# A change to a kernel

A Trainium2 kernel in raw Bass. Each change is traced through the code before it is run; then its result is given, and at the end why.

## The inputs

From the reference program:

~~~python
kernel_name = 'mk_macaron_d1_jaxref_r8_d56d55'
_drawn_inputs = setup_inputs
def setup_inputs(seed: int=0):
    np.random.seed(seed)
    _w = jnp.asarray
    def _L0_attn_setup():
        import jax, jax.numpy as jnp
        import numpy as np
        import math
        N_EMBD = 128
        N_HEAD = 16
        BLOCK_SIZE = 128
        B, T = (4, 128)
        key = jax.random.key(seed)
        ks = jax.random.split(key, 7)
        C = N_EMBD
        return {'x': jax.random.normal(ks[0], (B, T, C), dtype=jnp.float32), 'Wqk': jax.random.normal(ks[1], (C, 2 * C), dtype=jnp.float32) * 0.02, 'bqk': jnp.zeros((2 * C,), dtype=jnp.float32), 'Wgate': jax.random.normal(ks[2], (C, N_HEAD), dtype=jnp.float32) * 0.02, 'bgate': jnp.zeros((N_HEAD,), dtype=jnp.float32), 'Wproj': jax.random.normal(ks[3], (C, C), dtype=jnp.float32) * 0.02, 'bproj': jnp.zeros((C,), dtype=jnp.float32)}
    _L0_attn_in = _L0_attn_setup()
    def _L0_ffn_setup():
        import jax, jax.numpy as jnp
        import numpy as np
        B, T, D, E = (4, 128, 128, 8)
        HD = 4 * D
        key = jax.random.key(seed)
        k1, k2, k3, k4 = jax.random.split(key, 4)
        std = 0.5 * D ** (-0.5)
        bound = 3.0 ** 0.5 * std
        x = jax.random.normal(k1, (B, T, D), dtype=jnp.float32)
        router_w = jax.random.normal(k2, (E, D), dtype=jnp.float32) * 0.02
        expert_fc = jax.random.uniform(k3, (E, D, HD), dtype=jnp.float32, minval=-bound, maxval=bound)
        expert_proj = jax.random.normal(k4, (E, D, HD), dtype=jnp.float32) * 0.02
        return {'x': x, 'router_w': router_w, 'expert_fc': expert_fc, 'expert_proj': expert_proj}
    _L0_ffn_in = _L0_ffn_setup()
    _d = {'L0_attn_x': _L0_attn_in['x'], 'L0_attn_Wqk': _L0_attn_in['Wqk'], 'L0_attn_bqk': _L0_attn_in['bqk'], 'L0_attn_Wgate': _L0_attn_in['Wgate'], 'L0_attn_bgate': _L0_attn_in['bgate'], 'L0_attn_Wproj': _L0_attn_in['Wproj'], 'L0_attn_bproj': _L0_attn_in['bproj'], 'L0_ffn_router_w': _L0_ffn_in['router_w'], 'L0_ffn_expert_fc': _L0_ffn_in['expert_fc'], 'L0_ffn_expert_proj': _L0_ffn_in['expert_proj']}
    _x0 = _d['L0_attn_x']
    _d['L0_attn_x'] = jax.random.normal(jax.random.fold_in(jax.random.key(seed), 1), (8, 512, 128), dtype=_x0.dtype)
    del _x0
    return _d
def setup_inputs(seed=0):
    import zlib
    import numpy as np
    out = dict(_drawn_inputs(seed))
    spreads = {'L0_attn_bqk': (0.0, 0.8), 'L0_attn_bgate': (0.0, 0.8), 'L0_attn_bproj': (0.0, 0.1)}
    factors = {'L0_attn_Wqk': 8.0, 'L0_attn_Wgate': 8.0, 'L0_attn_Wproj': 8.0}
    for name, (base, spread) in spreads.items():
        noise = np.random.default_rng([zlib.crc32(name.encode()), seed]).standard_normal(out[name].shape)
        drawn = base * np.exp(spread * noise) if base else spread * noise
        out[name] = jnp.asarray(drawn.astype(out[name].dtype))
    for name, factor in factors.items():
        out[name] = (out[name] * factor).astype(out[name].dtype)
    return out
~~~

## The kernel

This version passes the check below. Parts that the changes do not touch are left out, as marked.

~~~python
import concourse.bass as bass
from concourse import mybir
from contextlib import ExitStack
B, T, C = 8, 512, 128
N_TILES = B * T // 128
N_HEADS, HEAD = 16, 8
WINDOWS = [max(4, 128 // 2 ** h) for h in range(N_HEADS)]
DENSE = 4
LIGHT = N_HEADS - DENSE
LC = LIGHT * HEAD
SHIFTS = 4
E, HID = 8, 512
KT = HID // 128
SEG = ((slice(0, 18), slice(18, N_TILES)), (slice(0, 20), slice(20, N_TILES)))
SEG_TILES = [[s.stop - s.start for s in segs] for segs in SEG]
# ... lines 16 to 19 left out
SCALE = HEAD ** -0.5
# ... lines 21 to 26 left out
GL = LK + LC
QKG = GL + N_HEADS
UNITS = 7
RG = 2
GROUPS = N_TILES // RG
X_IN = (slice(0, 2), slice(2, 10), slice(10, 18), slice(18, N_TILES))
LN1 = (slice(0, 8), slice(8, 18), slice(18, 25), slice(25, N_TILES))
LN2 = (slice(0, 8), slice(8, 16), slice(16, N_TILES))
LN_TILES = max(s.stop - s.start for s in LN2)
OUT_BANK = (2, 6)
ROW = 2 * C + 1
# ... lines 38 to 52 stand in the diff
    _at += _w
CONST_COLS = _at
SOON = CONST_AT["mask_first"][0]
def macaron(nc, x_in, w_qkg, b_qkg, w_q4, w_k4, b_q4, b_k4, w_proj, b_proj, w_router, w_fc, w_out, consts, out):
    f32, bf16, i32, u32 = mybir.dt.float32, mybir.dt.bfloat16, mybir.dt.int32, mybir.dt.uint32
    ALU, ACT, AX = mybir.AluOpType, mybir.ActivationFunctionType, mybir.AxisListType
    ds = bass.ds
    ctx = ExitStack()
    with ctx:
        def sb(name, shape, dt=f32):
            return ctx.enter_context(nc.sbuf_tensor(name, shape, dt))
        def sem(name):
# ... lines 65 to 72 stand in the diff
        yg = late[:, 0:N_TILES * C].rearrange("p (n c) -> p n c", c=C)
        P = late[:, N_TILES * C:].rearrange("p (u s k) -> p u s k", u=2, k=128)
        xid = late[:, 0:NB * (C + 1)].rearrange("p (n c) -> p n c", c=C + 1)
        sq = sb("sq", [128, LN_TILES, C])
        rowsum = sb("rowsum", [128, N_TILES])
        var = sb("var", [128, N_TILES])
        rstd = sb("rstd", [128, N_TILES])
# ... lines 80 to 83 left out
        wqkg = sb("wqkg", [128, QKG])
        bqkg = sb("bqkg", [128, QKG])
        wq4 = sb("wq4", [128, 128])
        wk4 = sb("wk4", [128, 128])
        bq4 = sb("bq4", [128, DENSE])
        bk4 = sb("bk4", [128, 1])
        wproj = sb("wproj", [128, C])
        bproj = sb("bproj", [128, C])
        wr = sb("wr", [128, E])
# ... lines 93 to 99 stand in the diff
        ident = const("ident")
        top = sb("top", [128, MOST])
        top2 = sb("top2", [128, MOST])
        tied = sb("tied", [128, MOST, E])
        hot = sb("hot", [128, E * MOST])
# ... lines 105 to 122 left out
        slot = sb("slot", [128, N_TILES], i32)
# ... lines 124 to 129 left out
        xs = sb("xs", [128, 2, C])
        xT = sb("xT", [128, 2, 128])
        fcb = sb("fcb", [128, 2, HID])
        hT = sb("hT", [128, 2, KT, 128])
        ys = sb("ys", [128, 2, C])
# ... lines 135 to 144 stand in the diff
        same = (early_same, late_same)
        qkg = sb("qkg", [128, 2, 4, QKG])
        ks = sb("ks", [128, 2, SHIFTS, 4, LC])
        ks4 = sb("ks4", [128, 2, SHIFTS, 4, HEAD])
        prod = sb("prod", [128, SHIFTS, 4, LC])
# ... lines 150 to 152 left out
        sc = sb("sc", [128, 4, LIGHT, 8])
        scm = sb("scm", [128, 8 * 4 * LIGHT])
        pl = sb("pl", [128, 8 * 4 * LIGHT])
        pl4 = pl[:, :].rearrange("p (t h s) -> p t h s", s=8, t=4)
        osh = sb("osh", [128, 4, LC])
        nmax = sb("nmax", [128, 4, DENSE])
        PT = sb("PT", [128, 2, SLOTS, 128])
# ... lines 160 to 164 left out
        lmax, gmax, o4 = small["lmax"], small["gmax"], small["o4"]
        den = small["den"].rearrange("p (t h) -> p t h", t=4)
        rc = small["rc"].rearrange("p (t h) -> p t h", t=4)
        fac_l = small["fac_l"].rearrange("p (t h) -> p t h", t=4)
        fac_d = sb("fac_d", [128, 4, DENSE])
        gated = fcb[:, 0, :].rearrange("p (t c) -> p t c", t=4)
        gT = fcb[:, 1, :]
# ... lines 172 to 201 left out
        rt_T_s = sem("route_transposes_copied")
# ... lines 203 to 225 left out
        y_s = sem("block_output_copied")
        bias_s = sem("output_bias_added")
        bq_s = sem("query_bias_scaled")
# ... lines 229 to 231 left out
        q_s = sem("dense_queries_ready")
        k_s = sem("dense_keys_ready")
        qkT_s = sem("dense_qk_copied")
        qkg_p_s = sem("qkg_ready")
        qkg_s = sem("qkg_biased")
        kw_s = sem("keys_written")
        ks_s = [sem(f"shifted_keys_loaded{n}") for n in range(2)]
        v_side_s = [sem(f"side_values_loaded{n}") for n in range(2)]
        s_s = sem("dense_scores_ready")
        nmax_s = sem("dense_max_ready")
        p_s = sem("dense_probs_ready")
        pt_s = sem("dense_probs_transposed")
        ptc_s = sem("dense_probs_copied")
        pv_s = sem("dense_outputs_ready")
        lprod_s = sem("light_products_ready")
        lsc_s = sem("light_scores_ready")
# ... lines 248 to 251 left out
        gated_s = sem("gated_ready")
        gp_s = sem("gated_transposed")
        gT_s = sem("gated_copied")
        proj_s = sem("projection_ready")
# ... lines 256 to 264 stand in the diff
            return sum(SEG_TILES[g][h] for g in range(f + 1)) - (0 if h else FIRST)
        def probs_after(i, n):
            return 16 * i + 4 + 2 * n
        def by_expert(a, k):
            return a[:, 0:E * k].rearrange("p (e t) -> p e t", e=E)
        def batch(i):
            return slice(4 * i, 4 * i + 4)
# ... lines 272 to 276 left out
            cuts = sorted({lo, hi, *(c for a in alone for c in (a, a + 1) if lo <= c <= hi)})
            return list(zip(cuts, cuts[1:]))
        def ahead(i, n, k):
            i, n = i + (n + k) // UNITS, (n + k) % UNITS
# ... lines 281 to 289 stand in the diff
        def normalise_batch(eng, i):
            eng.wait_ge(root_s, len(SEG[0]) + [4 * i < tiles.stop for tiles in LN2].index(True))
            if i:
                eng.wait_ge(a_px_s, i)
# ... lines 294 to 305 left out
        def light_parts(eng, i, u):
# ... lines 307 to 310 left out
            for s in range(SHIFTS):
                ins = eng.tensor_tensor(part[:, :, :, s].rearrange("p t (h d) -> p (t h) d", d=HEAD),
                                        ks[:, u, s, :, :].rearrange("p t (h d) -> p (t h) d", d=HEAD),
                                        pl4[:, :, :, SHIFTS + s].rearrange("p t h -> p (t h)").unsqueeze(2).to_broadcast(
                                            [128, 4 * LIGHT, HEAD]), ALU.mult)
# ... lines 316 to 322 left out
        def _(sp):
# ... lines 324 to 334 left out
            for dst, src in ((wqkg, w_qkg), (bqkg, b_qkg.to_broadcast([128, QKG - DENSE]))):
# ... lines 336 to 338 left out
                sp.dma_start(dst[:, LK:QKG], src[:, LC + DENSE * HEAD:QKG - DENSE]).then_inc(att_w_s, 16)
            for dst, src in ((wq4, w_q4), (wk4, w_k4), (bq4, b_q4), (bk4, b_k4), (wproj, w_proj)):
# ... lines 341 to 350 left out
            def store(f, j, v):
                if f:
                    return
                sp.wait_ge(y_s, 2 * j + v + 1)
# ... lines 355 to 382 left out
            def keys(i, u):
                sp.wait_ge(qkg_s, 2 * i + 2)
# ... lines 385 to 395 left out
                for h in range(1, DENSE):
                    sp.dma_start(v_side[SIDE[h]:SIDE[h] + PREV[h], u, :, (h - 1) * HV:(h - 1) * HV + HEAD],
                                 qkg[128 - PREV[h]:128, u, 0:3, DK + h * HV:DK + h * HV + HEAD]
# ... lines 399 to 409 left out
            sp.wait_ge(out_s, 16 * RUN)
        @block.gpsimd
        def _(pool):
# ... lines 413 to 424 left out
            for w, last in ((wqkg, 0.0), (bqkg, 1.0)):
                pool.memset(w[:, DK:LK].rearrange("p (h d) -> p h d", d=HV)[:, :, HEAD:HV], last).then_inc(cleared_s, 1)
            pool.wait_ge(cleared_s, 14)
            for h in range(1, DENSE):
                if h > 1:
                    pool.wait_ge(ones_s, h - 1)
                pool.memset(v_side[SIDE[h]:SIDE[h] + PREV[h], :, :, h * HV - 1:h * HV], 1.0).then_inc(ones_s, 1)
# ... lines 432 to 441 left out
            def put_out(blocks):
                for b in blocks:
                    pool.wait_ge(y_s, RUN + b + 1)
# ... lines 445 to 447 left out
            def gather(h, lo, hi):
                for v in range(2):
                    pool.wait_ge(st_s[v], 16 * ((min(NBS[0][h], RUN) + 1 - v) // 2))
                for t in range(lo, hi):
                    pool.indirect_dma_start(
                        out=yg[:, t, :], out_offset=None, in_=y_d[0:min(NBS[0][h], RUN) * 128, :],
# ... lines 454 to 493 left out
            for k in range(3):
                scatter(0, 0, slice(6 * k, 6 * k + 6), k + 1)
# ... lines 496 to 500 left out
            gather(1, SEG[0][1].start, N_TILES)
# ... lines 502 to 504 left out
            scatter(1, 0, slice(0, 6), 8)
            light_parts(pool, B - 1, (B - 1) % 2)
            scatter(1, 0, slice(6, 16), 8)
# ... lines 508 to 512 left out
            put_out(range(RUN))
        @block.scalar
        def _(act):
# ... lines 516 to 518 left out
            def normalise_rows(r, t0, t1):
                act.wait_ge(*r)
                for t in range(t0, t1):
                    ins = act.activation(xn[:, t, :], xn[:, t, :], ACT.Copy, scale=rstd[:, t:t + 1])
# ... lines 523 to 528 left out
            def square_sums(n, tiles):
                act.wait_ge(mean_s, n - 5)
                act.wait_ge(var_s, n)
                for t in range(tiles.start, tiles.stop):
                    ins = act.activation(sq[:, t - tiles.start, :], x[:, t, :], ACT.Square, bias=rowsum[:, t:t + 1],
                                         accum_out=var[:, t:t + 1])
                ins.then_inc(var_s, 1)
            def route_copy(f, g, banks):
                m = GROUPS * f + g
# ... lines 538 to 540 left out
                act.activation(rT[:, m % 2, :], bank[banks[g % 2]][:, 0:RG * 128], ACT.Copy).then_inc(rt_T_s, 1)
            def route_copy_batch(q, b):
                act.wait_ge(rt_px_s, GROUPS + q + 1)
                act.wait_ge(logit_s, GROUPS + q)
                act.activation(rT[:, :, :].rearrange("p u c -> p (u c)"), bank[b][:, :], ACT.Copy).then_inc(rt_T_s, 1)
            def copy_rows(f, j, v):
                if v == 0:
                    act.wait_ge(px_s, j + (NP * f + 1))
                act.activation(xT[:, v, :], bank[5][:, v * 128:(v + 1) * 128], ACT.Copy).then_inc(xT_s, 1)
# ... lines 550 to 552 left out
            def copy_weights(v):
                e = act.snap(its_expert[v], min_val=0, max_val=E - 1)
                act.activation(fcb[:, v, :], fc[:, ds(e, 1), :].rearrange("p e h -> p (e h)"), ACT.Copy)
            def squares_of(f, j, v):
                act.wait_ge(r_s, 2 * j + (RUN * f + v + 1))
                block_h = hT[:, v, :, :].rearrange("p k c -> p (k c)")
                act.activation(block_h, block_h, ACT.Square).then_inc(hT_s, 1)
            def ffn_step(f, j, left=2):
# ... lines 561 to 563 left out
                act.wait_ge(h_s, 2 * j + (RUN * f + 1))
# ... lines 565 to 569 left out
                act.wait_ge(h_s, 2 * j + (RUN * f + 2))
# ... lines 571 to 594 left out
                        ffn_step(f, lo)
                ffn_step(f, NP - 2, left=1)
                for w in late_work:
                    w()
                ffn_step(f, NP - 1, left=0)
# ... lines 600 to 613 stand in the diff
                    act.wait_ge(pt_s, UNITS * i)
# ... lines 615 to 621 stand in the diff
                        a0, w = a0 + w - 128, 128
                    act.activation(rows[:, to - w:to], s[:, a0:a0 + w], ACT.Exp, bias=nmax[:, t, h:h + 1]).then_inc(p_s, 1)
            def copy_probs(i, n):
                t = (n + 1) // 2
                act.wait_ge(pt_s, UNITS * i + n + 1)
# ... lines 627 to 629 left out
                act.activation(PT[:, t % 2, k.start:k.stop, :].rearrange("p s q -> p (s q)"),
                               bank[3][:, 0:128 * len(k)], ACT.Copy).then_inc(ptc_s, 1)
            def light_probs(i):
                act.wait_ge(lsc_s, i + 1)
                act.activation(pl[:, :], scm[:, :], ACT.Exp, scale=SCALE).then_inc(lp_s, 1)
            def gates(i):
                act.wait_ge(gl_s, i + 1)
# ... lines 637 to 643 stand in the diff
                    light_probs(i)
                if nxt:
                    dense_probs(*nxt)
                copy_probs(i, n)
                if i + 1 < B:
# ... lines 649 to 658 stand in the diff
                        gates(i + 1)
                if n == 5 and i + 1 < B:
                    light_probs(i)
                if n == 4 and i:
                    copy_gated(i - 1)
# ... lines 664 to 668 left out
            act.activation(centring, ident, ACT.Copy, bias=-1.0 / C).then_inc(centring_s, 1)
            act.wait_ge(wc_px_s, 1)
            act.activation(wrc[:, :], bank[2][:, 0:E], ACT.Copy).then_inc(wrc_s, 1)
            for g in range(GROUPS):
# ... lines 673 to 683 left out
            act.activation(identb[:, :], ident, ACT.Copy).then_inc(masks_s, 1)
            a, b_ = CONST_AT["mask_first"][0], CONST_AT["mask_rest"][1]
            act.activation(maskb[:, :], cst[:, a:b_], ACT.Copy).then_inc(masks_s, 1)
            normalise_rows((rstd_s, 1), SEG[0][1].start, N_TILES)
            act.wait_ge(expert_s, 1)
# ... lines 689 to 698 stand in the diff
            for i in range(B):
                for n in range(UNITS):
                    slot_of(i, n)
            copy_gated(B - 1)
            square_sums(13, batch(B - 2))
            route_copy_batch(B - 2, 3)
            act.wait_ge(expert_s, 3)
            ffn(1, {
                    SEG_TILES[1][0] // 2 - 2: [lambda: act.wait_ge(expert_s, 4)]},
                before=[lambda: route_copy_batch(B - 1, 7), lambda: square_sums(14, batch(B - 1))])
        @block.vector
        def _(dve):
# ... lines 711 to 715 left out
            def row_sums(tiles):
                step(nc.vector.tensor_reduce(rowsum[:, tiles], x[:, tiles, :], AX.X, ALU.add))
# ... lines 718 to 726 left out
            def sum_squares(n, tiles, at, more=False):
                dve.wait_ge(sq_s, n + 1)
                ins = nc.vector.tensor_reduce(var[:, tiles], squares_for(n)[:, at:at + len_of(tiles), :], AX.X, ALU.add)
# ... lines 730 to 754 left out
            def find_best(f, h, b):
# ... lines 756 to 759 left out
                dve.wait_ge(logit_s, GROUPS + SEG[1][h].stop // 4 if f else SEG[0][h].stop // RG)
                step(nc.vector.tensor_reduce(top[:, 0:k], logits, AX.X, ALU.max))
                nc.vector.tensor_tensor(tied[:, 0:k, :], logits, along(top[:, 0:k]), ALU.is_equal).then_inc(read_s, 1)
            def choose_first(f, h):
# ... lines 764 to 767 left out
                step(nc.vector.tensor_tensor(tied[:, 0:k, :], tied[:, 0:k, :],
                                             const("first_of_ties").unsqueeze(1).to_broadcast([128, k, E]), ALU.mult))
                step(nc.vector.tensor_reduce(top2[:, 0:k], tied[:, 0:k, :], AX.X, ALU.max))
# ... lines 771 to 778 left out
            def count_blocks(f, h, b):
                k = SEG_TILES[f][h]
                totals = bank[b][:, k * E:(k + 1) * E]
                dve.wait_ge(rank_s, 2 * f + h + 1)
                if h:
                    step(nc.vector.tensor_tensor(n_tok[:, :], totals, left[:, f, :], ALU.add))
                else:
                    step(nc.vector.tensor_copy(n_tok[:, :], totals))
                step(nc.vector.tensor_tensor(by_expert(over, k), n_tok[:, :].unsqueeze(2).to_broadcast([128, E, k]),
                                             const("full_blocks")[:, 1:k + 1].unsqueeze(1).to_broadcast([128, E, k]),
                                             ALU.is_gt if h else ALU.is_ge))
                step(nc.vector.tensor_reduce(n_blk[:, :], by_expert(over, k), AX.X, ALU.add))
                step(nc.vector.tensor_scalar(taken[:, :], n_blk[:, :], 128.0, None, ALU.mult))
                step(nc.vector.tensor_tensor_scan(blk_end[:, :], ones[:, 0:E], taken[:, :], 0.0, ALU.mult, ALU.add))
                step(nc.vector.tensor_tensor(base[:, :], blk_end[:, :], taken[:, :], ALU.subtract))
            def bases(f, h):
                each_128 = const("full_blocks")[:, 0:E]
                if h == 0:
                    step(nc.vector.tensor_tensor(shared[:, f, :], each_128, blk_end[:, E - 1:E].to_broadcast([128, E]), ALU.add))
                    step(nc.vector.tensor_tensor(shift[:, :], shared[:, f, :], blk_end[:, :], ALU.subtract))
                    return
                step(nc.vector.scalar_tensor_tensor(shift[:, :], base[:, :], float(128 * (E - 1)), each_128, ALU.add, ALU.subtract))
                step(nc.vector.tensor_tensor(base[:, :], shared[:, f, :], left[:, f, :], ALU.add))
                step(nc.vector.tensor_scalar(limit[:, :], shared[:, f, :], 128.0, None, ALU.add))
            def place_first(f, h, b):
                k = SEG_TILES[f][h]
                ranks, at, over_at = by_expert(bank[b], k), by_expert(slot_e, k), by_expert(beyond, k)
                each = lambda a: a.unsqueeze(2).to_broadcast([128, E, k])
                nc.vector.tensor_tensor(at, ranks, each(base[:, :]), ALU.add).then_inc(placed_s, 1)
                dve.wait_ge(placed_s, 2 * f + h + 1)
                step(nc.vector.tensor_tensor(over_at, at, each((limit if h else blk_end)[:, :]), ALU.is_ge))
                step(nc.vector.tensor_tensor(over_at, over_at, each(shift[:, :]), ALU.mult))
            def place_rest(f, h):
# ... lines 812 to 815 left out
                step(nc.vector.tensor_reduce(slot_f[:, 0:k], at.rearrange("p e t -> p t e"), AX.X, ALU.add))
                nc.vector.tensor_copy(slot[:, SEG[f][h]], slot_f[:, 0:k]).then_inc(slot_s, 1)
            def place_tokens(f, h, b):
                place_first(f, h, b)
                place_rest(f, h)
            def place_blocks(f, h):
                a, b = (0, SEG_TILES[f][0]) if h == 0 else (SEG_TILES[f][0], NB)
                blocks = b - a
                if h == 0:
                    step(nc.vector.tensor_tensor(left[:, f, :], n_tok[:, :], taken[:, :], ALU.subtract))
                    step(nc.vector.tensor_scalar(whole[:, f:f + 1], blk_end[:, E - 1:E], 1.0 / 128, None, ALU.mult))
                    step(nc.vector.tensor_tensor(later[:, f, :], const("block_no")[0:1, 0:NB],
                                                 whole[0:1, f:f + 1].to_broadcast([1, NB]), ALU.subtract))
                    step(nc.vector.scalar_tensor_tensor(past[:, 0:blocks, :],
                                                        const("block_no")[0:1, 0:blocks].unsqueeze(2).to_broadcast([1, blocks, E]), 128.0,
                                                        blk_end[0:1, :].unsqueeze(1).to_broadcast([1, blocks, E]), ALU.mult, ALU.is_ge))
                    step(nc.vector.tensor_reduce(expert_f[:, 0:blocks], past[:, 0:blocks, :], AX.X, ALU.add))
                    step(nc.vector.scalar_tensor_tensor(in_shared[:, 0:blocks], later[:, f, 0:blocks], float(-E),
                                                        past[:, 0:blocks, E - 1], ALU.add, ALU.mult))
                else:
# ... lines 836 to 838 left out
                    step(nc.vector.tensor_reduce(expert_f[:, 0:blocks], past[:, 0:blocks, :], AX.X, ALU.add))
# ... lines 840 to 844 left out
            def relu(f, j, v):
                dve.wait_ge(h_s, 2 * j + (RUN * f + v + 1))
                nc.vector.tensor_scalar(hT[:, v, :, :].rearrange("p k c -> p (k c)"), bank[v][:, :], 0.0, None,
                                        ALU.max).then_inc(r_s, 1)
            def copy_out(f, j, v, fresh=False):
                dve.wait_ge(py_s, 2 * j + (RUN * f + v + 1))
                made = bank[OUT_BANK[f] + v][:, 0:128]
                if f:
                    rest = xid[:, ds(2 * j + v, 1), 0:C]
                    nc.vector.scalar_tensor_tensor(rest, made.unsqueeze(1), 0.5, rest, ALU.mult, ALU.add).then_inc(y_s, 1)
# ... lines 855 to 857 left out
                nc.vector.tensor_copy(ys[:, v, :], made).then_inc(y_s, 1)
# ... lines 859 to 879 left out
                    dve.wait_ge(gath_s[g], 64)
                nc.vector.scalar_tensor_tensor(x[:, tiles, :], yg[:, tiles, :], 0.5, x[:, tiles, :],
                                               ALU.mult, ALU.add).then_inc(xres_s, 1)
                dve.wait_ge(xres_s, n)
# ... lines 884 to 901 stand in the diff
                nc.vector.tensor_reduce(sc[:, :, 0, 0:SHIFTS].rearrange("p t s -> p s t"), prod4[:, :, :, :], AX.X, ALU.add)
                step(nc.vector.tensor_reduce(sc[:, :, :, SHIFTS:].rearrange("p t h s -> p s (t h)"),
                                             prod[:, :, :, :].rearrange("p s t (h d) -> p s (t h) d", d=HEAD),
                                             AX.X, ALU.add))
                step(nc.vector.tensor_tensor(sc[:, 0, :, :], sc[:, 0, :, :],
                                             const("light_mask").rearrange("p (s h) -> p h s", s=8), ALU.add))
            def light_scores(i):
                scm_s = scm[:, :].rearrange("p (a s) -> p a s", s=8)
                sc_s = sc[:, :, :, :].rearrange("p t h s -> p (t h) s")
                step(nc.vector.tensor_reduce(lmax, sc_s, AX.X, ALU.max))
                nc.vector.tensor_tensor(scm_s, sc_s, lmax.unsqueeze(2).to_broadcast([128, 4 * LIGHT, 8]),
                                        ALU.subtract).then_inc(lsc_s, 1)
            def gate_logits(i):
                g = qkg[:, i % 2, :, GL:]
                dve.wait_ge(qkg_s, 2 * i + 2)
                if i:
                    dve.wait_ge(ge_s, i)
                step(nc.vector.tensor_reduce(gmax, g, AX.X, ALU.max))
# ... lines 920 to 923 left out
            def light_outputs(i):
                dve.wait_ge(lpart_s, i + 1)
                nc.vector.tensor_reduce(o4, part4[:, :, :, :].rearrange("p t d s -> p (t d) s"), AX.X, ALU.add)
                nc.vector.tensor_reduce(den, pl4, AX.X, ALU.add)
                step(nc.vector.tensor_reduce(osh[:, :, :].rearrange("p t c -> p (t c)"),
                                             part[:, :, :, :].rearrange("p t c s -> p (t c) s"), AX.X, ALU.add))
                step(nc.vector.tensor_tensor(osh[:, :, 0:HEAD], osh[:, :, 0:HEAD],
                                             o4.rearrange("p (t d) -> p t d", d=HEAD), ALU.add))
            def gate(i):
                u = i % 2
                dve.wait_ge(ge_s, i + 1)
                step(nc.vector.tensor_reduce(gsum[:, :], ge[:, u, :, :], AX.X, ALU.add))
                nc.vector.tensor_tensor(dg[:, :, DENSE:], den, gsum[:, :].unsqueeze(2).to_broadcast([128, 4, LIGHT]), ALU.mult)
# ... lines 937 to 945 left out
                nc.vector.tensor_tensor(gated[:, :, DENSE * HEAD:].rearrange("p t (h d) -> p t h d", d=HEAD),
                                        osh[:, :, :].rearrange("p t (h d) -> p t h d", d=HEAD),
                                        over_d(fac_l), ALU.mult)
                nc.vector.tensor_tensor(gated[:, :, 0:DENSE * HEAD].rearrange("p t (h d) -> p t h d", d=HEAD),
                                        dense[:, :, :, 0:HEAD],
                                        over_d(fac_d[:, :, :]), ALU.mult).then_inc(gated_s, 1)
            def attended(i):
# ... lines 953 to 959 stand in the diff
            besides = {
                (0, 2): lambda: light_products(nc.vector, 0, 0),
                (0, 0): lambda: (residual(LN2[1], 3), row_sums(LN2[1]), centre(LN2[1])),
                (0, 3): lambda: (variance(5, LN2[1]), scaled_variance(5, LN2[1])),
# ... lines 964 to 971 stand in the diff
            }
            def slot_of(i, n):
                nxt = ahead(i, n, 2)
                if nxt:
# ... lines 976 to 989 left out
                early = i + 1 == B
                if n == 3 - early:
# ... lines 992 to 997 left out
                if n == 4 - early:
# ... lines 999 to 1007 left out
            nc.vector.tensor_scalar(rest[:, :], const("below"), -1.0, None, ALU.add).then_inc(rest_s, 1)
# ... lines 1009 to 1022 left out
            count_blocks(0, 0, 4)
            bases(0, 0)
# ... lines 1025 to 1032 left out
            count_blocks(0, 1, 3)
            bases(0, 1)
# ... lines 1035 to 1048 left out
            nc.vector.tensor_copy(token.bitcast(i32), const("token"))
# ... lines 1050 to 1073 left out
            count_blocks(1, 1, 2)
            bases(1, 1)
# ... lines 1076 to 1081 left out
        def _(pe):
            def route_turn(g, banks):
                pe.wait_ge(x_in_s[[RG * g < tiles.stop for tiles in X_IN].index(True)], 16)
                if g > 1:
                    pe.wait_ge(rt_T_s, g - 1)
                for k in range(RG):
                    mm = pe.transpose(bank[banks[g % 2]][:, k * 128:(k + 1) * 128], x[:, RG * g + k, :], ident)
                mm.then_inc(rt_px_s, 1)
            def route_logits(g, b):
                tiles = SEG[0][RG * g >= SEG[0][1].start]
                pe.wait_ge(rt_T_s, g + 1)
                for k in range(RG):
                    at = 512 - (tiles.stop - RG * g - k) * E
                    mm = pe.matmul(bank[b][:, at:at + E], rT[:, g % 2, k * 128:(k + 1) * 128], wrc[:, :], start=True, stop=True)
                mm.then_inc(logit_s, 1)
            def route_turn_batch(q, b):
                pe.wait_ge(att_s, q + 1)
                if q == 5:
                    pe.wait_ge(placed_s, 3)
                for t in range(4):
                    mm = pe.transpose(bank[b][:, t * 128:(t + 1) * 128], x[:, 4 * q + t, :], ident)
                mm.then_inc(rt_px_s, 1)
            def route_logits_batch(q):
                tiles = SEG[1][4 * q >= SEG[1][1].start]
                pe.wait_ge(rt_T_s, GROUPS + q + 1)
                for t in range(4):
                    at = 512 - (tiles.stop - 4 * q - t) * E
                    mm = pe.matmul(bank[4][:, at:at + E], rT[:, t // 2, t % 2 * 128:(t % 2 + 1) * 128], wrc[:, :],
                                   start=True, stop=True)
                mm.then_inc(logit_s, 1)
            def rank(f, h, b):
                pe.wait_ge(hot_s, 2 * f + h + 1)
                cols = SEG_TILES[f][h] * E
                k = SEG_TILES[f][h]
                pe.matmul(bank[b][:, 0:cols], rest[:, :], hot[:, 0:cols], start=True, stop=False)
                pe.wait_ge(so_far_s, 2 * f + h + 1)
                pe.matmul(bank[b][:, 0:cols], ones[:, 0:128], so_far[:, 0:cols], start=False, stop=True)
                pe.matmul(bank[b][:, cols:cols + E], ones[:, 0:128], by_expert(so_far, k)[:, :, k - 1],
                          start=True, stop=True).then_inc(rank_s, 1)
            def keep_busy(n):
                for k in range(n):
                    pe.matmul(bank[0][:, :], ident, cst[:, 0:512], start=True, stop=True)
            def turn_rows(f, j):
                pe.wait_ge(ld_s, (j + (NP * f + 1)) * 16)
                for v in range(2):
                    mm = pe.transpose(bank[5][:, v * 128:(v + 1) * 128], xs[:, v, :], ident)
                mm.then_inc(px_s, 1)
            def first_products(f, j, v, first=False):
                if v == 0 or first:
                    pe.wait_ge(xT_s, 2 * j + (2 * NP * f + v + 1))
                for k in range(KT):
                    mm = pe.matmul(bank[v][:, k * 128:(k + 1) * 128], fcb[:, v, k * 128:(k + 1) * 128], xT[:, v, :],
                                   start=True, stop=True)
                mm.then_inc(h_s, 1)
            def second_products(f, j, v):
                e = pe.value_load(expert[0:1, ds(2 * j + v, 1)], min_val=0, max_val=E - 1)
                pe.wait_ge(hT_s, 2 * j + (RUN * f + v + 1))
                for k in range(KT):
                    mm = pe.matmul(bank[OUT_BANK[f] + v][:, 0:128], hT[:, v, k, :], wo[:, ds(e, 1), k, :],
                                   start=(k == 0), stop=(k == KT - 1))
                mm.then_inc(py_s, 1)
# ... lines 1143 to 1163 left out
                        ffn_step(f, lo)
                for w in work.get(NP - 1, ()):
                    w()
                ffn_step(f, NP - 1, last=True)
# ... lines 1168 to 1174 stand in the diff
            def dense_queries(i):
# ... lines 1176 to 1206 stand in the diff
                if UNITS * i + n:
                    pe.wait_ge(ptc_s, UNITS * i + n)
                for c, k in enumerate(slots(n)):
                    mm = pe.transpose(bank[3][:, c * 128:(c + 1) * 128], P[:, (n + 1) // 2 % 2, P_SLOT[k], :], ident)
                mm.then_inc(pt_s, 1)
            def outputs(i, t):
                pe.wait_ge(ptc_s, UNITS * i + 2 * t + 1)
                if t == 0:
                    pe.wait_ge(qkg_s, 2 * i + 2)
# ... lines 1216 to 1221 left out
                o = lambda h, to: bank[4][:, (t * DENSE + h) * HV:(t * DENSE + to) * HV]
# ... lines 1223 to 1226 left out
                    pe.wait_ge(v_side_s[u], 16 * (DENSE - 1) * (i // 2 + 1))
                    pe.matmul(o(1, DENSE), PT[:, t % 2, SLOTS - 1, :], v_side[:, u, t - 1, :], start=True, stop=False)
                for h in range(1, DENSE):
                    mm = pe.matmul(o(h, h + 1), PT[:, t % 2, h + 1, :], v(t, h), start=(t == 0), stop=(t == 0 or h == DENSE - 1))
# ... lines 1231 to 1246 stand in the diff
                nxt = ahead(i, n, 2)
                if nxt:
                    scores(*nxt)
                if n == 0 and i:
# ... lines 1251 to 1256 left out
                if i + 1 < B:
                    if n == 0:
                        turn_batch(i + 1)
                    if n == 1:
                        dense_queries(i + 1)
                        project_tiles(i + 1, 0)
                    if n == 2:
                        dense_keys(i + 1)
                    if n == 3:
                        project_tiles(i + 1, 1)
# ... lines 1267 to 1270 left out
                        project(i - 1)
                if i not in GATE_LATE and n in (2, 3):
                    outputs(i, n - 2)
                if (i, n) == (6, 2):
# ... lines 1275 to 1284 stand in the diff
            pe.wait_ge(route_w_s, 16)
            pe.wait_ge(centring_s, 1)
            pe.matmul(bank[2][:, 0:E], centring, wr[:, :], start=True, stop=True).then_inc(wc_px_s, 1)
            route_turn(0, (6, 7))
            pe.wait_ge(wrc_s, 1)
            pe.wait_ge(cleared_s, 8)
            for g in range(GROUPS):
                if g + 1 < GROUPS:
                    route_turn(g + 1, (6, 7))
                route_logits(g, 4 if RG * g < SEG[0][0].stop else 3)
                if g == 8:
                    pe.wait_ge(rest_s, 1)
                    rank(0, 0, 4)
            rank(0, 1, 3)
# ... lines 1299 to 1301 left out
            ffn(0, {})
            pe.wait_ge(att_w_s, 16 * 12)
            pe.wait_ge(cleared_s, 14)
            pe.wait_ge(masks_s, 2)
# ... lines 1306 to 1317 stand in the diff
            outputs(B - 1, 3)
            keep_busy(3)
            turn_gated(B - 1)
            project(B - 1)
            pe.wait_ge(ptc_s, UNITS * B)
            route_turn_batch(B - 2, 3)
            route_logits_batch(B - 2)
            route_turn_batch(B - 1, 7)
            route_logits_batch(B - 1)
            keep_busy(1)
            rank(1, 1, 2)
            keep_busy(1)
            ffn(1, {})
def kernel(**inputs):
# ... lines 1332 to 1345 left out
    light = np.where(p[:, None, None] < o[None, :, None], -BIG, np.zeros((128, 8, LIGHT)))
    consts = {
        "ident": np.eye(128), "below": np.triu(np.ones((128, 128)), 1),
        "mask_first": np.concatenate([m[:, 128:] for m in off], axis=1),
        "mask_rest": np.concatenate([m[:, 128 - v:] for m, v in zip(off, PREV)], axis=1),
        "light_mask": light.reshape(128, -1),
# ... lines 1352 to 1354 left out
        "token": p[:, None] + 128 * np.arange(N_TILES)[None, :],
        "head_scale": SCALE * (p[:, None] // 32 == np.arange(DENSE)[None, :]),
# ... lines 1357 to 1379 left out
~~~

## The check

Each version is built for the chip and then run in the instruction-level simulator with its race detector on. The run must end, and the outputs must be finite and agree with the reference within bounds. A version can fail by a data race, a semaphore race, a deadlock, NaN or inf, wrong values, a read of memory that it has not written, or a refusal by the build. The simulator fills memory that was never written with NaN and refuses most reads of bytes that still belong to an earlier tile.

## Change 1, to the kernel above

~~~diff
--- before.py
+++ after.py
@@ -38,15 +38,13 @@
 NO_TOKEN = 2.0
 PAD = 8
 PREV = [min(w, 128) for w in WINDOWS[:DENSE]]
-SCORE_AT = []
-for h in range(DENSE):
-    SCORE_AT.append((h // 2, 0 if h % 2 == 0 else 128 + PREV[h - 1]))
-BANK_COLS = [sum(128 + PREV[h] for h in (0, 1)), sum(128 + PREV[h] for h in (2, 3))]
+REST_AT = [DENSE * 128 + sum(128 + v for v in PREV[:h]) for h in range(DENSE + 1)]
+SCORE_BANKS = ((0, 1), (7, 2))
 SLOTS = DENSE + 2
 SIDE = [0, 128 - PREV[1], 0, PREV[2]]
 P_SLOT = (0, 1, 3, 4, 5, 2)
 CONST = {"ident": 128, "below": 128, "first_of_ties": E, "block_no": max(max(n) for n in NBS), "full_blocks": MOST,
-         "token": N_TILES, "head_scale": DENSE, "mask_first": DENSE * 128, "mask_rest": sum(BANK_COLS), "light_mask": LIGHT * 8}
+         "token": N_TILES, "head_scale": DENSE, "mask_first": DENSE * 128, "mask_rest": REST_AT[DENSE] - REST_AT[0], "light_mask": LIGHT * 8}
 CONST_AT, _at = {}, 0
 for _n, _w in CONST.items():
     CONST_AT[_n] = (_at, _at + _w)
@@ -65,8 +63,9 @@
             return ctx.enter_context(nc.semaphore(name))
         bank = [ctx.enter_context(nc.psum_tensor(f"bank{i}", [128, 512], f32)) for i in range(8)]
         small = {}
+        operands = sb("operands", [128, 256])
         for n, a, w in (("lmax", 0, 48), ("gmax", 48, 4), ("o4", 64, 32), ("den", 96, 48), ("rc", 144, 64), ("fac_l", 208, 48)):
-            small[n] = bank[2][:, a:a + w]
+            small[n] = operands[:, a:a + w]
         rows = sb("rows", [128, N_TILES, ROW])
         xn, x, token = rows[:, :, 0:C], rows[:, :, C:2 * C], rows[:, :, 2 * C]
         late = sb("late", [128, N_TILES * C + 2 * DENSE * 256])
@@ -93,7 +92,7 @@
         cst = sb("cst", [128, CONST_COLS])
         ones = sb("ones", [128, max(128, E * MOST)])
         identb = sb("identb", [128, 128], bf16)
-        maskb = sb("maskb", [128, DENSE * 128 + sum(BANK_COLS)], bf16)
+        maskb = sb("maskb", [128, REST_AT[DENSE]], bf16)
         def const(name):
             a, b = CONST_AT[name]
             return cst[:, a:b]
@@ -135,10 +134,10 @@
         no_token = hT[:, :, :, :].rearrange("p v k c -> p (v k c)")[:, 0:ROW]
         xb = sb("xb", [128, 4, C])
         xnT = sb("xnT", [128, 2, 4 * 128])
-        bq4s = sb("bq4s", [128, DENSE])
-        qT = sb("qT", [128, 2, DENSE, 512])
+        bq = sb("bq", [128, 1])
         kT = sb("kT", [128, 2, 512])
-        early = qT[:, :, :, :].rearrange("p u h c -> p (u h c)")
+        early = sb("early", [128, 2 * DENSE * 512])
+        qT = early[:, 0:2 * 512].rearrange("p (u c) -> p u c", u=2)
         early_sq = early[:, 0:LN1[1].stop * C].rearrange("p (n c) -> p n c", c=C)
         centring = early[:, LN1[1].stop * C:(LN1[1].stop + 1) * C]
         early_same = early[:, (LN1[1].stop + 1) * C:(LN1[1].stop + 5) * C].rearrange("p (h c) -> p h c", h=2)
@@ -256,9 +255,10 @@
         att_s = sem("attention_added")
         out_s = sem("output_stored")
         FILL = 8
-        PROJ_BANK = [7] * 5 + [5] + [7] * 2
         GATE_LATE = (1, 2, B - 2, B - 1)
         RUN = 2 * NP - 1
+        GATED_BANK = [5] * 5 + [6] + [5] * 2
+        CHOICE_BANK = 5
         FIRST = 13
         LATE = ((0, 8), (8, 2 * CROSS[1]), (2 * CROSS[1], 20), (20, 30), (30, NB))
         def placed(f, h):
@@ -281,9 +281,11 @@
             return (i, n) if i < B else None
         def unit(n):
             if n == 0:
-                return 0, [(h, h * 128, 128) for h in range(DENSE)]
+                return 0, [(h, h // 2 * 128, 128) for h in range(DENSE)]
             t, k = (n + 1) // 2, (n - 1) % 2
-            return t, [(h, SCORE_AT[h][1], 128 + PREV[h]) for h in (2 * k, 2 * k + 1)]
+            return t, [(h, 0, 128 + PREV[h]) for h in (2 * k, 2 * k + 1)]
+        def scores_of(i, n, h):
+            return bank[SCORE_BANKS[(n + i) % 2][h % 2]]
         def slots(n):
             return range(1, DENSE + 1) if n == 0 else range(3) if n % 2 else range(3, SLOTS)
         block = ctx.enter_context(nc.Block())
@@ -600,14 +602,12 @@
             def copy_batch(i):
                 act.wait_ge(a_px_s, i + 1)
                 act.activation(xnT[:, i % 2, :], bank[6][:, :], ACT.Copy).then_inc(a_xT_s, 1)
-            def copy_queries(i, heads):
+            def copy_queries(i):
                 act.wait_ge(q_s, i + 1)
-                for h in heads:
-                    act.activation(qT[:, i % 2, h, :], bank[7][:, :], ACT.Identity, bias=bq4s[:, h:h + 1],
-                                   scale=const("head_scale")[:, h:h + 1]).then_inc(qkT_s, 1)
+                act.activation(qT[:, i % 2, :], bank[5][:, :], ACT.Identity, bias=bq[:, 0:1], scale=SCALE).then_inc(qkT_s, 1)
             def copy_keys(i):
                 act.wait_ge(k_s, i + 1)
-                act.activation(kT[:, i % 2, :], bank[6][:, :], ACT.Identity, bias=bk4[:, 0:1]).then_inc(qkT_s, 1)
+                act.activation(kT[:, i % 2, :], bank[5][:, :], ACT.Identity, bias=bk4[:, 0:1]).then_inc(qkT_s, 1)
             def dense_probs(i, n):
                 act.wait_ge(nmax_s, UNITS * i + n + 1)
                 if n == 1 and i:
@@ -615,7 +615,7 @@
                 t, heads = unit(n)
                 rows = P[:, t % 2, :, :].rearrange("p s k -> p (s k)")
                 for h, a0, w in heads:
-                    s, to = bank[(n + i) % 2], 128 * (P_SLOT[h + 1] + 1)
+                    s, to = scores_of(i, n, h), 128 * (P_SLOT[h + 1] + 1)
                     if 1 < h and 128 < w:
                         side = 128 * P_SLOT[SLOTS - 1] + SIDE[h]
                         act.activation(rows[:, side:side + w - 128], s[:, a0:a0 + w - 128], ACT.Exp, bias=nmax[:, t, h:h + 1])
@@ -637,7 +637,7 @@
                 act.activation(ge[:, i % 2, :, :], gl[:, :, :], ACT.Exp).then_inc(ge_s, 1)
             def copy_gated(i):
                 act.wait_ge(gp_s, i + 1)
-                act.activation(gT, bank[6][:, :], ACT.Copy).then_inc(gT_s, 1)
+                act.activation(gT, bank[GATED_BANK[i]][:, :], ACT.Copy).then_inc(gT_s, 1)
             def slot_of(i, n):
                 nxt = ahead(i, n, 1)
                 if (i, n) == (B - 1, 4):
@@ -649,10 +649,10 @@
                     if n == 0:
                         copy_batch(i + 1)
                 if i >= 2 and n == 0:
-                    route_copy_batch(i - 2, 7)
+                    route_copy_batch(i - 2, 5)
                 if i + 1 < B:
-                    if n in (1, 2):
-                        copy_queries(i + 1, (2 * n - 2, 2 * n - 1))
+                    if n == 1:
+                        copy_queries(i + 1)
                     if n == 3:
                         copy_keys(i + 1)
                     if n == 6:
@@ -689,10 +689,12 @@
             act.wait_ge(ffn_w_s, 32)
             ffn(0, {SEG_TILES[0][0] // 2 - 2: [lambda: act.wait_ge(expert_s, 2)]}, late_work=[lambda: squares(4, LN2[0])])
             act.wait_ge(att_w_s, 16 * 12)
-            act.activation(bq4s[:, :], bq4[:, :], ACT.Copy, scale=SCALE).then_inc(bq_s, 1)
+            for h in range(DENSE):
+                own = slice(32 * h, 32 * h + 32)
+                act.activation(bq[own, 0:1], bq4[own, h:h + 1], ACT.Copy, scale=SCALE).then_inc(bq_s, 1)
             copy_batch(0)
-            act.wait_ge(bq_s, 1)
-            copy_queries(0, range(DENSE))
+            act.wait_ge(bq_s, DENSE)
+            copy_queries(0)
             copy_keys(0)
             gates(0)
             dense_probs(0, 0)
@@ -884,18 +886,20 @@
             def add_bias(i, k):
                 dve.wait_ge(qkg_p_s, 2 * i + k + 1)
                 nc.vector.tensor_tensor(qkg[:, i % 2, 2 * k:2 * k + 2, :],
-                                        bank[5][:, 0:2 * QKG].rearrange("p (t c) -> p t c", t=2),
+                                        bank[6][:, 0:2 * QKG].rearrange("p (t c) -> p t c", t=2),
                                         bqkg[:, :].unsqueeze(1).to_broadcast([128, 2, QKG]), ALU.add).then_inc(qkg_s, 1)
             def dense_max(i, n):
                 dve.wait_ge(s_s, UNITS * i + n + 1)
                 t, heads = unit(n)
-                s = bank[(n + i) % 2]
                 if n == 0:
-                    mx = nc.vector.tensor_reduce(nmax[:, 0, :], s[:, :].rearrange("p (h k) -> p h k", h=DENSE),
-                                                 AX.X, ALU.max, negate=True)
+                    for h in (0, 1):
+                        s = scores_of(i, n, h)[:, 0:256].rearrange("p (g k) -> p g k", g=2)
+                        mx = nc.vector.tensor_reduce(nmax[:, 0, :].rearrange("p (g h) -> p h g", h=2)[:, h, :], s,
+                                                     AX.X, ALU.max, negate=True)
                 else:
                     for h, a0, w in heads:
-                        mx = nc.vector.tensor_reduce(nmax[:, t, h:h + 1], s[:, a0:a0 + w], AX.X, ALU.max, negate=True)
+                        mx = nc.vector.tensor_reduce(nmax[:, t, h:h + 1], scores_of(i, n, h)[:, a0:a0 + w], AX.X, ALU.max,
+                                                     negate=True)
                 mx.then_inc(nmax_s, 1)
             def light_sums(i):
                 dve.wait_ge(lprod_s, i + 1)
@@ -953,7 +957,7 @@
                 dve.wait_ge(proj_s, i + 1)
                 dve.wait_ge(bias_s, i + 1)
                 nc.vector.tensor_tensor(x[:, ds(i * 4, 4), :],
-                                        bank[PROJ_BANK[i]][:, :].rearrange("p (t c) -> p t c", t=4),
+                                        bank[6][:, :].rearrange("p (t c) -> p t c", t=4),
                                         x[:, ds(i * 4, 4), :], ALU.add).then_inc(att_s, 1)
             def half_attended(i):
                 dve.wait_ge(att_s, i)
@@ -964,8 +968,8 @@
                 (1, 1): lambda: (row_sums(LN2[2]), means(LN2[2])),
                 (2, 1): lambda: (variance(6, LN2[2]), scaled_variance(6, LN2[2])),
                 (6, 2): lambda: choose(1, 0, 4),
-                (6, 4): lambda: (count_blocks(1, 0, 7), bases(1, 0)),
-                (6, 5): lambda: place_first(1, 0, 7),
+                (6, 4): lambda: (count_blocks(1, 0, CHOICE_BANK), bases(1, 0)),
+                (6, 5): lambda: place_first(1, 0, CHOICE_BANK),
                 (6, 6): lambda: place_rest(1, 0),
                 (7, 6): lambda: place_blocks(1, 0),
                 (B - 1, 5): lambda: light_outputs(B - 1),
@@ -1168,7 +1172,7 @@
             def turn_batch(i):
                 pe.wait_ge(xb_s, i + 1)
                 if i >= 3:
-                    pe.wait_ge(gT_s, i - 2)
+                    pe.wait_ge(att_s, i - 2)
                 for t in range(4):
                     mm = pe.transpose(bank[6][:, t * 128:(t + 1) * 128], xb[:, t, :], ident)
                 mm.then_inc(a_px_s, 1)
@@ -1176,31 +1180,34 @@
                 pe.wait_ge(a_xT_s, i + 1)
                 if i >= 3:
                     pe.wait_ge(rt_T_s, GROUPS + i - 2)
-                pe.matmul(bank[7][:, :], wq4[:, :], xnT[:, i % 2, :], start=True, stop=True).then_inc(q_s, 1)
+                pe.matmul(bank[5][:, :], wq4[:, :], xnT[:, i % 2, :], start=True, stop=True).then_inc(q_s, 1)
             def dense_keys(i):
-                pe.matmul(bank[6][:, :], wk4[:, :], xnT[:, i % 2, :], start=True, stop=True).then_inc(k_s, 1)
+                pe.wait_ge(qkT_s, 2 * i + 1)
+                pe.matmul(bank[5][:, :], wk4[:, :], xnT[:, i % 2, :], start=True, stop=True).then_inc(k_s, 1)
             def project_tiles(i, k):
                 if 2 * i + k:
                     pe.wait_ge(qkg_s, 2 * i + k)
                 for v in range(2):
                     t = 2 * k + v
-                    mm = pe.matmul(bank[5][:, v * QKG:(v + 1) * QKG], xnT[:, i % 2, t * 128:(t + 1) * 128], wqkg[:, :],
+                    mm = pe.matmul(bank[6][:, v * QKG:(v + 1) * QKG], xnT[:, i % 2, t * 128:(t + 1) * 128], wqkg[:, :],
                                    start=True, stop=True)
                 mm.then_inc(qkg_p_s, 1)
             def scores(i, n):
                 if n == 0:
-                    pe.wait_ge(qkT_s, (DENSE + 1) * (i + 1))
+                    pe.wait_ge(qkT_s, 2 * (i + 1))
                 back = ahead(i, n, -2)
                 if back[0] >= 0:
                     pe.wait_ge(p_s, probs_after(*back))
                 t, heads = unit(n)
-                s, u = bank[(n + i) % 2], i % 2
-                cols = heads[-1][1] + heads[-1][2]
-                a = 0 if n == 0 else DENSE * 128 + ((n - 1) % 2) * BANK_COLS[0]
-                pe.matmul(s[:, 0:cols], identb[:, :], maskb[:, a:a + cols], start=True, stop=False)
-                for h, a0, w in heads:
-                    mm = pe.matmul(s[:, a0:a0 + w], qT[:, u, h, t * 128:(t + 1) * 128],
-                                   kT[:, u, (t + 1) * 128 - w:(t + 1) * 128], start=False, stop=h == heads[-1][0])
+                u = i % 2
+                for g in range(0, len(heads), 2):
+                    for h, a0, w in heads[g:g + 2]:
+                        m = h * 128 if n == 0 else REST_AT[h]
+                        pe.matmul(scores_of(i, n, h)[:, a0:a0 + w], identb[:, :], maskb[:, m:m + w], start=True, stop=False)
+                    for h, a0, w in heads[g:g + 2][::-1]:
+                        own = slice(32 * h, 32 * h + 32)
+                        mm = pe.matmul(scores_of(i, n, h)[:, a0:a0 + w], qT[own, u, t * 128:(t + 1) * 128],
+                                       kT[own, u, (t + 1) * 128 - w:(t + 1) * 128], start=False, stop=True)
                 mm.then_inc(s_s, 1)
             def turn_probs(i, n):
                 pe.wait_ge(p_s, probs_after(i, n))
@@ -1231,16 +1238,21 @@
                 mm.then_inc(pv_s, 1)
             def turn_gated(i):
                 pe.wait_ge(gated_s, i + 1)
-                pe.wait_ge(qkT_s, (DENSE + 1) * min(i + 3, B))
+                pe.wait_ge(qkT_s, 2 * min(i + 3, B))
+                if GATED_BANK[i] == 6:
+                    pe.wait_ge(qkg_s, 2 * B)
+                if i >= B - 2:
+                    pe.wait_ge(rt_T_s, GROUPS + B - 2)
                 for t in range(4):
-                    mm = pe.transpose(bank[6][:, t * 128:(t + 1) * 128], gated[:, t, :], ident)
+                    mm = pe.transpose(bank[GATED_BANK[i]][:, t * 128:(t + 1) * 128], gated[:, t, :], ident)
                 mm.then_inc(gp_s, 1)
             def project(i):
                 pe.wait_ge(gT_s, i + 1)
-                if PROJ_BANK[i] == 5:
-                    pe.wait_ge(qkg_s, 2 * B)
+                pe.wait_ge(qkg_s, 2 * min(i + 3, B))
+                if i >= B - 2:
+                    pe.wait_ge(att_s, i)
                 for t in range(4):
-                    mm = pe.matmul(bank[PROJ_BANK[i]][:, t * 128:(t + 1) * 128], gT[:, t * 128:(t + 1) * 128], wproj[:, :],
+                    mm = pe.matmul(bank[6][:, t * 128:(t + 1) * 128], gT[:, t * 128:(t + 1) * 128], wproj[:, :],
                                    start=True, stop=True)
                 mm.then_inc(proj_s, 1)
             def slot_of(i, n):
@@ -1275,10 +1287,10 @@
                     pe.wait_ge(gated_s, i)
                     route_logits_batch(i - 2)
                 if (i, n) == (6, 3):
-                    pe.wait_ge(qkT_s, (DENSE + 1) * (i + 1) + DENSE)
-                    rank(1, 0, 7)
+                    pe.wait_ge(qkT_s, 2 * B)
+                    rank(1, 0, CHOICE_BANK)
                 if i >= 2 and n == 0:
-                    route_turn_batch(i - 2, 7)
+                    route_turn_batch(i - 2, 5)
                 if i >= 2 and i != 6 and n == 4:
                     route_logits_batch(i - 2)
             pe.wait_ge(const_s, 16)
@@ -1306,12 +1318,12 @@
             pe.wait_ge(ones_s, DENSE - 1)
             turn_batch(0)
             dense_queries(0)
+            project_tiles(0, 0)
             dense_keys(0)
-            for k in range(2):
-                project_tiles(0, k)
+            project_tiles(0, 1)
             scores(0, 0)
+            pe.wait_ge(y_s, RUN)
             scores(0, 1)
-            pe.wait_ge(y_s, RUN)
             for i in range(B):
                 for n in range(UNITS):
                     slot_of(i, n)
~~~

### Trace

1. Hunks in order.
   - Constants: `REST_AT` and `SCORE_BANKS` replace `SCORE_AT` and `BANK_COLS`.
   - `small` moves from bank 2 to SBUF `operands`. `maskb` is resized by name only.
   - `bq4s` becomes `bq` [128,1]. `qT` becomes a [128,2,512] view of `early`.
   - `PROJ_BANK` goes; `GATED_BANK` and `CHOICE_BANK` come.
   - `unit`/`scores_of`: scores use bank pairs (0,1) and (7,2).
   - ACT: one query copy (bank 5), keys from bank 5, gated from `GATED_BANK`, route copies from bank 5, four `bq` activations.
   - DVE: `add_bias` and `attended` read bank 6; `dense_max` reads two banks; `count_blocks` and `place_first` of the first choice in slots (6, 4) and (6, 5) use bank 5.
   - PE: new waits in `turn_batch`, `dense_keys`, `turn_gated` and `project`; scores use 32-row operands; the prologue is reordered and the `y_s` wait moves.

2. Mask indices. PREV is 128, 64, 32, 16, so the widths are 256, 192, 160, 144. `REST_AT` is 512, 768, 960, 1120, 1264. "mask_rest" concatenates heads in that order, after 512 columns of "mask_first". Slices `m:m+w` hit the right head, and each region fits a 512-column bank.

3. Does the head split keep the mathematics? "head_scale" was `SCALE * (p // 32 == h)`, so the old `qT` head h was, up to its bias column, non-zero only on partitions 32h..32h+31. The new `qT[own, ...]` and `kT[own, ...]` use exactly those rows, with `scale=SCALE`. `bq[own]` takes `bq4[own, h]*SCALE`; all four blocks fill 128 partitions. `bq_s` reaches 4 and the wait is for `DENSE`. Both operands start at 0/32/64/96, which are legal row tiles.

4. Row tiles and PSUM. The Trainium skill's PSUM page says TensorE writes from different row tiles into one bank × quadrant may collide. With n=0 the order is mask0(A), mask1(B), h1(B), h0(A), mask2(A), mask3(B), h3(B), h2(A). Neighbouring narrow matmuls h1,h0 go to different banks. Between h0 and h2, both in A, stand full-height masks that need every row group, including those h0 and h1 occupy. For n>0 there is one pair in two banks. mask2's start clears bits across A, but head 0 has already received its only accumulation, and columns 0:128 keep their data. Nothing adds to them later.

5. `dense_max` at n=0: bank h holds heads h and h+2 at columns 0 and 128. The output view `(g h)` at h gives heads 2g+h, so shapes [128,2] match. The increment rides on the second reduce of a FIFO engine. ACT reads after `nmax_s`, and `p_s` grows by 16 per batch, as `probs_after` says. Parity (i+n)%2 equals that of 7i+n, so pairs alternate, and `scores` waits on the unit two back.

6. First use of banks 7 and 2. `scores(0, 1)` takes pair (7,2). Bank 2 was the output bank of `ffn(0)`, read by `copy_out`, which increments `y_s`. The wait `y_s, RUN` now stands before `scores(0, 1)`. `scores(0, 0)` uses banks 0 and 1, whose relu reads precede `hT_s`, already waited for in `second_products`. Bank 7's route copies were waited for in `route_logits`.

7. Prologue on banks 5 and 6. `dense_queries(0)` waits `a_xT_s` 1, so `copy_batch(0)` has left bank 6 and earlier ACT row copies have left bank 5. `project_tiles(0, 0)` writes bank 6. `dense_keys(0)` waits `qkT_s` 1, the query copy. `project_tiles(0, 1)` waits `qkg_s` 1. `scores(0, 0)` waits `qkT_s` 2. No circle appears.

8. Bank 6 in steady state, i=3: `turn_batch(4)` waits `att_s` 2, so `attended(1)` has read bank 6. `project_tiles(4, 0)` follows the `a_xT_s` wait; `(4, 1)` waits `qkg_s` 9; `project(2)` waits `qkg_s` 10; then `attended(2)`, and `turn_batch(5)` waits `att_s` 3. Closed.

9. What about `turn_batch(1)` and `turn_batch(2)`, which have no such wait? For batch 1, `scores(0, 2)` waits `p_s` 4; on ACT `gates(0)` precedes `dense_probs(0, 0)` and waits `gl_s`, behind DVE's `qkg_s` 2. For batch 2, `scores(1, 2)` waits `p_s` 20, which needs `dense_max(1, 0)`, issued in DVE's slot (0,5). `project_tiles(1, 1)` is issued in PE's slot (0,3). The slot of `add_bias(1, 1)` is among left-out lines; if it stands before slot (0,5)'s maximum, the order holds. This stays the weakest link, though not a shown fault.

10. Bank 5 in steady state, i=3: `route_turn_batch(1, 5)` waits `att_s` 2, after `project(1)` waited for the gated copy. `dense_queries(4)` waits `rt_T_s` GROUPS+2, the copy of route batch 1. Keys wait `qkT_s` 9. `turn_gated(2)` waits `qkT_s` 10. Each reader is covered.

11. Batch 6: `rank(1, 0, 5)` waits `qkT_s` 16, all keys copied. It is read by `count_blocks` and `place_first`. `turn_gated(5)` therefore uses bank 6 and waits `qkg_s` 16; `project(5)` overwrites it only after `gT_s` 6. `route_turn_batch(5, 5)` waits `placed_s` 3, set by the last DVE read of the ranks. `turn_gated(6)` waits `rt_T_s` GROUPS+6, the copy of batch 5. `project(6)` waits `att_s` 6 and `project(7)` waits 7.

12. Can the added waits deadlock? `turn_batch(i+1)` waits for `attended(i-2)`, fed by `project(i-2)` in the previous batch; `route_turn_batch(i-2)` waits for the same count later in the same slot. `project(i-1)`'s `qkg_s` needs only `project_tiles(i+1, 1)`, issued earlier. The place of `attended` on DVE is left out, but no printed line closes a circle.

13. Tail. Unit (7,6) has odd parity and sits in banks 7 and 2. PE waits `ptc_s` 56 before `route_turn_batch(7, 7)` and `rank(1, 1, 2)`, and `turn_probs(7, 6)` has waited for every probability. `keep_busy(3)` writes bank 0 after `outputs(7, 3)` waited `ptc_s` 56. `ffn(1)`'s bank 6 is covered by `att_s` 8.

14. `operands`: same offsets, largest end 256, and every view printed is written and read by DVE with the same `step` calls. `qT` occupies 1024 columns of `early`, a subset of the old alias, written after `ffn(0)`. SBUF grows by about 1 KiB; the total cannot be formed.

15. Weighing: no printed line shows a fault. The riskiest new access is PE's write of bank 6 in `turn_batch` against DVE's reads; it is closed by `pe.wait_ge(att_s, i - 2)` for i≥3 and, for early batches, through `p_s`. The residual risk is a race at `turn_batch(2)`, or a cycle in unseen slots. The forecast is that it passes.

Verdict before the run: it passes the check (chance of passing: 82 in 100).

### Result

The version failed with a data race.

~~~text
PsumBankConflict: PSUM bank conflict (core 0): PE WRITE(bank1) and the earlier PE WRITE(bank1) both use PSUM bank 1, partitions 0-31, and nothing orders them: the earlier instruction is PE instruction #441 and engine PE is only synchronized with PE instructions through #436. PSUM collision: two Tensor Engine matmuls from different row tiles (stationary operands at SBUF partitions 32 and 96, tiling mode 32x128) write the same PSUM bank quadrant (partitions 0-127 and 0-127) without ordering. The PE array runs different row tiles of one tiling mode concurrently; on trn2 this is NRT error 1004 (PSUM_COLLISION) at 4 or more fp32 columns per matmul and silently wrong sums at 1-2 columns.
Prior Instruction I-3780 :  PE Matmult out=[dt.float32@bank1_set:[[512, 128], [1, 128]]] in=[dt.float32@kT_set+32768:[[1024, 32], [1, 128]], dt.float32@early_set+131072:[[4096, 32], [1, 128]]] start_tensor_calc=False stop_tensor_calc=True tile_size=(32, 128) tile_position=(32, 0) 
Current Instruction I-3784 :  PE Matmult out=[dt.float32@bank1_set+128:[[512, 128], [1, 128]]] in=[dt.float32@kT_set+98304:[[1024, 32], [1, 128]], dt.float32@early_set+393216:[[4096, 32], [1, 128]]] start_tensor_calc=False stop_tensor_calc=True tile_size=(32, 128) tile_position=(96, 0) 
~~~

## Trying a fix

The message names two TensorE writes to `bank1`, I-3780 from row tile 32 at column 0 and I-3784 from row tile 96 at column 128. In `scores(0, 0)`, `scores_of` picks the bank by `h % 2`, so these are heads 1 and 3 in their `own` rows. The order is h1, h0, mask2, mask3, h3: five instructions, 3780 to 3784. Step 4 lets the full-height masks separate the pairs, but queue order does not count, and the prior write is #441 while PE has synchronized only through #436. The change's 32-row operands set it off. Heads 0 and 2 share bank 0 in the same way. A repair must make the second pair wait for completion of the first. Units with n>0 hold one pair in two banks and wait on `p_s` before reuse, so only n=0 needs it.

~~~diff
--- before.py
+++ after.py
@@ -238,4 +238,5 @@
         v_side_s = [sem(f"side_values_loaded{n}") for n in range(2)]
         s_s = sem("dense_scores_ready")
+        pair_s = sem("first_score_pair_ready")
         nmax_s = sem("dense_max_ready")
         p_s = sem("dense_probs_ready")
@@ -1205,8 +1206,12 @@
                         m = h * 128 if n == 0 else REST_AT[h]
                         pe.matmul(scores_of(i, n, h)[:, a0:a0 + w], identb[:, :], maskb[:, m:m + w], start=True, stop=False)
+                    if g:
+                        pe.wait_ge(pair_s, i + 1)
                     for h, a0, w in heads[g:g + 2][::-1]:
                         own = slice(32 * h, 32 * h + 32)
                         mm = pe.matmul(scores_of(i, n, h)[:, a0:a0 + w], qT[own, u, t * 128:(t + 1) * 128],
                                        kT[own, u, (t + 1) * 128 - w:(t + 1) * 128], start=False, stop=True)
+                    if g + 2 < len(heads):
+                        mm.then_inc(pair_s, 1)
                 mm.then_inc(s_s, 1)
             def turn_probs(i, n):
~~~

Head 0 is the last matmul of the first pair, and matmuls complete in order, so its increment covers head 1 too. The wait before heads 3 and 2 then orders both shared banks. Batch i raises `pair_s` to i+1 before waiting, so no circle arises, and the last matmul still carries only `s_s`. One more semaphore should fit. The main risk is a later fault the first hid, such as bank 6 at `turn_batch(2)`. Chance of passing: 80 in 100.

The patched version passed the check.

The run confirms that waiting on `pair_s` before heads 3 and 2 clears the report, and no later fault shows, at `turn_batch(2)` or elsewhere; the patched version was not run on a chip. The patch cures the fault and keeps the split into 32-row operands. It gives up any overlap of heads 3 and 2 with the first pair, across banks too. No other printed line needs the wait. The attempt says that a repair must make the second pair wait; that is too strong, since giving each row tile its own bank would also keep their writes apart.

## Why change 1 failed

The deciding rule is on the Trainium skill's PSUM page and in the message: different row tiles may not access one PSUM bank at the same time, and software must synchronize them. Before the change each head's `qT[:, u, h, ...]` was 128 partitions high, so the score matmuls formed no separate row tiles.

Whether the chip would collide is unclear. The page measured such collisions, but the runs here do not show whether an intervening full-height mask matmul keeps the two heads apart.

The trace in hindsight. Step 4 went wrong. It cited the row-tile rule, listed the right order and then closed on "stand full-height masks that need every row group, including those h0 and h1 occupy". That took occupancy of the array as an order, although the PSUM page it cites asks for software synchronization and none was printed between the pairs. It argued the point only for h0 and h2 in bank A; h1 and h3 in bank B were never followed.

Step 15 then said that no printed line shows a fault, although the printed `scores` and `scores_of` put heads 1 and 3, and heads 0 and 2, in one bank from different row tiles with no wait between. It named the bank 6 write in `turn_batch` as the riskiest access. The patched version leaves those lines unchanged, and its run reported no fault there.

To carry over. When a change splits a full-height matmul into 32-row operands, list every pair of different row tiles writing one PSUM bank and quadrant, and check that a completion wait orders them, or give each row tile its own bank. An intervening full-height matmul does not satisfy this checker.
